# A change to a kernel

A Trainium2 kernel in raw Bass. Each change is traced through the code before it is run; then its result is given, and at the end why.

## The inputs

The reference program's inputs, by name, type and shape:

~~~text
L0_attn_x: float32 [4, 2048, 256]
L0_attn_rkv_w: float32 [1536, 256]
L0_attn_out_w: float32 [256, 512]
L0_attn_time_decay: float32 [256]
L0_attn_time_first: float32 [256]
L0_attn_time_decay_rev: float32 [256]
L0_attn_time_first_rev: float32 [256]
L0_ffn_gate_w: float32 [32, 256]
L0_ffn_gate_b: float32 [32]
L0_ffn_w1: float32 [32, 257, 1024]
L0_ffn_w2: float32 [32, 1025, 256]
L1_attn_wq: float32 [256, 256]
L1_attn_wk: float32 [256, 256]
L1_attn_wv: float32 [256, 256]
L1_ffn_router_prob: float32 [4, 512, 4]
L1_ffn_norm_w: float32 [256]
L1_ffn_norm_b: float32 [256]
L1_ffn_q_w: float32 [256, 256]
L1_ffn_q_b: float32 [256]
L1_ffn_k_w: float32 [256, 256]
L1_ffn_k_b: float32 [256]
L1_ffn_v_w: float32 [256, 256]
L1_ffn_v_b: float32 [256]
L1_ffn_o_w: float32 [256, 256]
L1_ffn_o_b: float32 [256]
~~~

## The kernel

This version passes the check below. Parts that the changes do not touch are left out, as marked.

~~~python
from contextlib import ExitStack
import concourse.bass as bass
from concourse import mybir
F32 = mybir.dt.float32
F32R = mybir.dt.float32r
ALU = mybir.AluOpType
ACT = mybir.ActivationFunctionType
AX_X = mybir.AxisListType.X
P = 128
B, T, D = 4, 2048, 256
TOK = B * T
GT = 512
J = GT // P
# ... lines 14 to 16 left out
def wait(eng, sem, value, step=None):
    if isinstance(value, int):
        if value > 0:
            eng.wait_ge(sem, value)
        return
    eng.wait_ge(sem, value)
    if step is not None:
        eng.sem_inc(step, 1)
def peeled(eng, n, body, last=False):
    body(0)
    end = n - 1 if last else n
    if end > 1:
        with eng.Fori(1, end) as i:
            body(i)
    if last:
        body(n - 1)
def following(b, e, n):
    if e + 1 < n:
        return b, e + 1
    return None if isinstance(b, int) and b == B - 1 else (b + 1, 0)
class Chain:
    def __init__(self, eng, sem, per_round, step=None):
        self.eng, self.sem, self.per, self.step = eng, sem, per_round, step
# ... lines 40 to 42 left out
    def mark(self, ins):
        self.k += 1
        assert self.k <= self.per
        ins.then_inc(self.sem, 1)
    def settle(self, apart=False):
        wait(self.eng, self.sem, self.i * self.per + self.k, self.step if apart else None)
    def link(self, ins, apart=False):
# ... lines 50 to 53 left out
class Mem:
# ... lines 55 to 60 left out
    def sb(self, name, shape, dt=F32):
        return self.ctx.enter_context(self.nc.sbuf_tensor(f"{self.tag}_{name}", shape, dt))
    def ps(self, name, shape, dt=F32):
        return self.ctx.enter_context(self.nc.psum_tensor(f"{self.tag}_{name}", shape, dt))
    def sem(self, name):
        self.sems.append(self.nc.alloc_semaphore(name=f"{self.tag}_{name}"))
        return self.sems[-1]
def group(v, g):
    if isinstance(g, int):
# ... lines 70 to 78 left out
        ins = nc.vector.bn_stats(stats[:, j, :], src[:, j, :])
    ch.link(ins, apart=True)
    for j in range(J):
        ins = nc.vector.bn_aggr(mv[:, j, :], stats[:, j, :])
# ... lines 83 to 86 left out
def ln_apply(nc, src, mv, rstd, dst):
    for j in range(J):
        ins = nc.vector.tensor_scalar(dst[:, j, :], src[:, j, :], mv[:, j, 0:1], rstd[:, j:j + 1],
                                      ALU.subtract, ALU.mult)
    return ins
def phase_norm_x(nc, x_v, ident_d, xnT_d):
    with ExitStack() as ctx:
        m = Mem(nc, ctx, "nx")
        X = [m.sb(f"X{u}", [P, J, D]) for u in range(2)]
        XN = [m.sb(f"XN{u}", [P, J, D]) for u in range(2)]
# ... lines 97 to 102 left out
        ident = m.sb("ident", [P, P])
        PT = [m.ps(f"PT{u}", [P, CC, GT]) for u in range(2)]
        loaded = [m.sem(f"loaded{u}") for u in range(2)]
        stored = [m.sem(f"stored{u}") for u in range(2)]
        const_ld, half_set, var_ready, rstd_ready, xn_ready = (m.sem(n) for n in (
            "const_ld", "half_set", "var_ready", "rstd_ready", "xn_ready"))
        turned, evac, dve_chain, pool_chain, dve_step, pool_step = (m.sem(n) for n in (
            "turned", "evac", "dve_chain", "pool_chain", "dve_step", "pool_step"))
        out_v = xnT_d.rearrange("c p (g t) -> g p c t", t=GT)
        block = ctx.enter_context(nc.Block())
        R = NG // 2
        @block.sync
        def _(sp):
            sp.dma_start(ident[:, :], ident_d).then_inc(const_ld, 16)
# ... lines 117 to 121 left out
        @block.vector
        def _(dve):
# ... lines 124 to 134 left out
        @block.gpsimd
        def _(pool):
# ... lines 137 to 147 left out
        @block.tensor
        def _(pe):
            pe.wait_ge(const_ld, 16)
            def body(i):
                for u in range(2):
# ... lines 153 to 155 left out
                    for c in range(CC):
                        for j in range(J):
                            ins = nc.tensor.transpose(PT[u][:, c, j * P:(j + 1) * P],
                                                      XN[u][:, j, c * P:(c + 1) * P], ident[:, :])
                    ins.then_inc(turned, 1)
            peeled(pe, R, body)
        @block.scalar
        def _(act):
            def body(i):
                for u in range(2):
                    g = 2 * i + u
                    wait(act, turned, g + 1)
                    wait(act, stored[u], 16 * i)
                    nc.scalar.activation(XT[u][:, :, :], PT[u][:, :, :], ACT.Copy).then_inc(evac, 1)
                    wait(act, evac, g + 1)
                    act.dma_start(group(out_v, g), XT[u][:, :, :]).then_inc(stored[u], 16)
            peeled(act, R, body)
            for u in range(2):
                act.wait_ge(stored[u], 16 * R)
def phase_attention(nc, tag, H, DH, scale, qk_d, v_d, out_d, ident_d):
    N = B * H
    NBLK = T // P
    W = 512
    NCH = T // W
    NQ = 3 * DH
    TWO = NQ + 2 <= 64
    HALVES = (0, 64) if TWO else (0,)
    VW = 32
# ... lines 184 to 254 stand in the diff
        KT = [m.sb(f"KT{u}", [P, T], F32R) for u in range(NBUF)]
        VS = [m.sb(f"VS{u}", [P, NBLK, VW]) for u in range(NBUF)]
        PB = m.sb("PB", [P, NPB, W])
        AVS = [m.sb(f"AVS{u}", [P, W]) for u in range(2)]
        NM4 = m.sb("NM4", [P, NBLK, NMX // NBLK])
        NM = m.sb("NM", [P, NBLK])
        NMF = m.sb("NMF", [NBLK, P])
        NMR = m.sb("NMR", [NBLK, 2, P], F32R)
        ident = m.sb("ident", [P, P])
        if TWO:
            O = [m.sb(f"O{u}", [P, NBLK, DH]) for u in range(2)]
            REC = [m.sb(f"REC{u}", [P, W // P, NCH]) for u in range(2)]
# ... lines 267 to 283 stand in the diff
        NLOAD = 6 * len(HALVES) + 1
        NSTORE = 1 if TWO else NCH
        block = ctx.enter_context(nc.Block())
# ... lines 287 to 297 stand in the diff
                return 16 * NLOAD * (n // NBUF + 1)
            return 16 // NBUF * NLOAD * (n - s) + 16 * NLOAD * (s // NBUF + 1)
        @block.sync
        def _(sp):
            sp.dma_start(ident[:, :], ident_d).then_inc(const_ld, 16)
# ... lines 303 to 309 stand in the diff
                        sp.dma_start(QT[u][h + k * DH:h + (k + 1) * DH, :].bitcast(F32),
                                     group(qk_d[0, part], it)).then_inc(loaded[u], 16)
                    for k, part in enumerate((0, 1, 0)):
                        sp.dma_start(KT[u][h + k * DH:h + (k + 1) * DH, :].bitcast(F32),
                                     group(qk_d[1, part], it)).then_inc(loaded[u], 16)
                sp.dma_start(VS[u][:, :, :], group(v_d, it)).then_inc(loaded[u], 16)
            def m_row(it, s):
                wait(sp, nmr_ready, it + 1, sp_step)
                for h in HALVES:
                    for a in range(2):
# ... lines 320 to 330 stand in the diff
            for it in range(3):
                load(it, it)
            m_row(0, 0)
            def window(n, s):
# ... lines 335 to 345 stand in the diff
        def _(pool):
            for u in range(NBUF):
                for h in HALVES:
                    lo = (h + NQ) // 32 * 32
                    ins = nc.gpsimd.memset(KT[u][lo:lo + 32, :].bitcast(F32), 1.0)
                ins.then_inc(preset, 1)
            if not TWO:
                pool.wait_ge(preset, NBUF)
                nc.gpsimd.memset(ONES[:, :], 1.0).then_inc(preset, 1)
            def m_parts(it, seq):
                wait(pool, mrow, 32 * len(HALVES) * it)
                wait(pool, ring_got, seq + 1, pool_step)
                nc.gpsimd.tensor_copy(NMR[:, 0, :], NMF[:, :]).then_inc(nmr_split, 1)
                wait(pool, nmr_split, it + 1)
                nc.gpsimd.tensor_tensor(NMR[:, 1, :], NMF[:, :], NMR[:, 0, :].bitcast(F32),
                                        ALU.subtract).then_inc(nmr_ready, 1)
# ... lines 362 to 383 stand in the diff
            pe.wait_ge(const_ld, 16)
            pe.wait_ge(preset, NBUF if TWO else NBUF + 1)
            def max_scores(it, s, x, seq, r):
                u = s % NBUF
                if x == 0:
# ... lines 389 to 395 stand in the diff
                ins.then_inc(ring_put, 1)
            def max_turn(it, seq, r):
                wait(pe, nm_ready, it + 1)
                wait(pe, ring_got, seq - RING + 1, pe_step)
# ... lines 400 to 494 stand in the diff
                b, c = divmod(x, NMX // NBLK)
                if x == 0:
                    wait(dve, nm_ready, it)
                wait(dve, ring_put, seq + 1)
                nc.vector.tensor_reduce(NM4[:, b, c:c + 1], MX[r][:, :, :].rearrange("p a n -> p (a n)"),
                                        AX_X, ALU.max, negate=True).then_inc(ring_got, 1)
                if x == NMX - 1:
                    wait(dve, ring_got, seq + 1)
                    nc.vector.tensor_reduce(NM[:, :], NM4[:, :, :], AX_X, ALU.min).then_inc(nm_ready, 1)
            def take_turned(it, seq, r):
# ... lines 505 to 527 stand in the diff
                wait(dve, ostored[s % 2], 8 * NSTORE * it - 8 * NSTORE * (s % 2))
                nc.vector.tensor_tensor(O[s % 2][:, :], AVS[s % 2][:, :], REC[s % 2][:, :],
                                        ALU.mult).then_inc(norm_done, 1)
            for x in range(NMX):
# ... lines 532 to 562 stand in the diff
    NU = len(UNITS)
    with ExitStack() as ctx:
        m = Mem(nc, ctx, "wkv")
        WT = m.sb("WT", [P, CC, 6 * D])
        XT = m.sb("XT", [P, CC, T])
        K, V, R = ([m.sb(f"{q}{u}", [P, TC]) for u in range(4)] for q in "KVR")
        MN, NUM, DEN = ([m.sb(f"{q}{u}", [P, TC + 1]) for u in range(2)] for q in ("MN", "NUM", "DEN"))
        E1S, E2S, E1, E2, EV, T2, Y = ([m.sb(f"{q}{u}", [P, TC]) for u in range(2)]
                                       for q in ("E1S", "E2S", "E1", "E2", "EV", "T2", "Y"))
        T1 = m.sb("T1", [P, TC])
        T3 = m.sb("T3", [P, TC])
        decay = m.sb("decay", [P, 2 * CC])
        w = m.sb("w", [P, 2 * CC])
        u_ = m.sb("u", [P, 2 * CC])
        PQ = [m.ps(f"PQ{q}", [P, TC]) for q in range(3)]
        const_ld, x_ld, w_exp, w_ready, proj, evac, mscan, dd = (m.sem(n) for n in (
            "const_ld", "x_ld", "w_exp", "w_ready", "proj", "evac", "mscan", "dd"))
        pd, relu, ex, pv, beta, chain, stored0, stored1, step = (m.sem(n) for n in (
            "pd", "relu", "ex", "pv", "beta", "chain", "stored0", "stored1", "step"))
        stored = [stored0, stored1]
        mrec = m.sem("recip")
        x_v = xnT_d.rearrange("c p (b t) -> b p c t", t=T)
        y_v = ycat_d.rearrange("q p (b t) -> b q p t", t=T)
        block = ctx.enter_context(nc.Block())
# ... lines 587 to 591 left out
        @block.sync
        def _(sp):
# ... lines 594 to 596 left out
            def store(b, n):
                dr, h, c = UNITS[n]
                yb = group(y_v, b)
                wait(sp, beta, NU * b + n + 1)
                sp.dma_start(yb[dr * CC + h, :, span(dr, c):span(dr, c) + TC],
                             Y[n % 2][:, :]).then_inc(stored[n % 2], 16)
            def body(b):
                wait(sp, proj, 3 * NU * b)
                sp.dma_start(XT[:, :, :], group(x_v, b)).then_inc(x_ld, 16)
                if not isinstance(b, int) or b > 0:
                    store(b - 1, NU - 1)
                for n in range(NU - 1):
                    store(b, n)
            peeled(sp, B, body)
            store(B - 1, NU - 1)
            for s in stored:
                sp.wait_ge(s, 16 * B * NU // 2)
        @block.tensor
        def _(pe):
            pe.wait_ge(const_ld, 48)
            def body(b):
                wait(pe, x_ld, 16 * b + 16)
                for n, (dr, h, c) in enumerate(UNITS):
# ... lines 620 to 631 left out
        @block.scalar
        def _(act):
# ... lines 634 to 636 left out
            def body(b):
                for n, (dr, h, c) in enumerate(UNITS):
# ... lines 639 to 641 left out
                    for q, (dst, f) in enumerate(((K, ACT.Copy), (V, ACT.Copy), (R, ACT.Sigmoid))):
# ... lines 643 to 654 left out
        @block.gpsimd
        def _(pool):
            def body(b):
                for n, (dr, h, c) in enumerate(UNITS):
# ... lines 659 to 669 left out
                    nc.gpsimd.tensor_tensor(EV[s][:, :], E2S[s][:, :], V[n % 4][:, :],
                                            ALU.mult).then_inc(pv, 1)
                    wait(pool, ex, 4 * g + 3)
                    nc.gpsimd.tensor_tensor(T2[s][:, :], E2[s][:, :], V[n % 4][:, :],
                                            ALU.mult).then_inc(pv, 1)
            peeled(pool, B, body)
        @block.vector
        def _(dve):
            dve.wait_ge(w_exp, 1)
            nc.vector.tensor_scalar(w[:, :], w[:, :], -1.0, None, ALU.mult).then_inc(w_ready, 1)
            dve.wait_ge(w_ready, 1)
            LINKS = 10
            def alpha(b, n):
                dr, h, c = UNITS[n]
                j, s, g = dr * CC + h, n % 2, NU * b + n
                base = 0 if isinstance(b, int) and g == 0 else LINKS * g - 9
# ... lines 686 to 696 left out
            def outputs(b, n):
                dr, h, c = UNITS[n]
                s, g = n % 2, NU * b + n
                base = LINKS * g + 2 if not (isinstance(b, int) and g == NU * B - 1) else LINKS * g + 1
                if c == 0:
                    nc.vector.memset(NUM[s][:, 0:1], 0.0).then_inc(chain, 1)
                    nc.vector.memset(DEN[s][:, 0:1], 0.0).then_inc(chain, 1)
                else:
                    nc.vector.tensor_copy(NUM[s][:, 0:1], NUM[1 - s][:, TC:TC + 1]).then_inc(chain, 1)
                    nc.vector.tensor_copy(DEN[s][:, 0:1], DEN[1 - s][:, TC:TC + 1]).then_inc(chain, 1)
                wait(dve, chain, base + 2)
                wait(dve, pv, 2 * g + 1)
                nc.vector.tensor_tensor_scan(NUM[s][:, 1:TC + 1], E1S[s][:, :], EV[s][:, :], NUM[s][:, 0:1],
                                             ALU.mult, ALU.add).then_inc(chain, 1)
                nc.vector.tensor_tensor_scan(DEN[s][:, 1:TC + 1], E1S[s][:, :], E2S[s][:, :], DEN[s][:, 0:1],
                                             ALU.mult, ALU.add).then_inc(chain, 1)
                wait(dve, ex, 4 * g + 4)
                wait(dve, chain, base + 3)
                nc.vector.tensor_tensor(T1[:, :], E1[s][:, :], NUM[s][:, 0:TC], ALU.mult).then_inc(chain, 1)
                wait(dve, chain, base + 4)
                nc.vector.tensor_tensor(T3[:, :], E1[s][:, :], DEN[s][:, 0:TC], ALU.mult).then_inc(chain, 1)
                wait(dve, pv, 2 * g + 2)
                wait(dve, chain, base + 5)
                nc.vector.tensor_tensor(T1[:, :], T1[:, :], T2[s][:, :], ALU.add).then_inc(chain, 1)
                wait(dve, chain, base + 6)
                nc.vector.tensor_tensor(T3[:, :], T3[:, :], E2[s][:, :], ALU.add).then_inc(chain, 1)
                wait(dve, chain, base + 7)
                wait(dve, evac, 3 * g + 3)
                nc.vector.tensor_tensor(T1[:, :], T1[:, :], R[n % 4][:, :], ALU.mult).then_inc(chain, 1)
                wait(dve, chain, base + 8)
                nc.vector.reciprocal(T3[:, :], T3[:, :]).then_inc(mrec, 1)
                wait(dve, mrec, g + 1)
                wait(dve, chain, base + 9)
                wait(dve, stored[s], 8 * NU * b + 16 * (n // 2))
                nc.vector.tensor_tensor(timed(Y[s][:, :], dr), T1[:, :], T3[:, :], ALU.mult).then_inc(beta, 1)
            def body(b):
                for n in range(NU):
                    alpha(b, n)
                    if n > 0:
                        outputs(b, n - 1)
                    elif not isinstance(b, int) or b > 0:
                        outputs(b - 1, NU - 1)
            peeled(dve, B, body)
            outputs(B - 1, NU - 1)
# ... lines 741 to 743 left out
def phase_rows(nc, tag, src_kind, src, x_d, xnew_d, ident_d, post_kind, post, xn_d=None):
    E4 = T // GT
    NL = 3 if post_kind == "sliced" else 2
    H, DH = (HEADS1, DH1) if post_kind == "rope" else (HEADS2, DH2)
    with ExitStack() as ctx:
        m = Mem(nc, ctx, tag)
        X = [m.sb(f"X{u}", [P, J, D]) for u in range(2)]
        XN = [m.sb(f"XN{u}", [P, J, D]) for u in range(2)]
# ... lines 752 to 756 left out
        ident = m.sb("ident", [P, P])
        PT = m.ps("PT", [P, CC, GT])
        if src_kind != "heads":
            PA = m.ps("PA", [P, J, D])
# ... lines 761 to 768 left out
        if post_kind == "gate":
# ... lines 770 to 772 left out
            PG = m.ps("PG", [EXPERTS, GT])
# ... lines 774 to 779 left out
        if post_kind == "rope":
# ... lines 781 to 784 left out
            QK = [m.ps(f"QK{u}", [P, 2 * D]) for u in range(2)]
            PV = m.ps("PV", [P, 2, D])
            PQ = m.ps("PQ", [P, GT])
        if post_kind == "sliced":
            XI = [m.sb(f"XI{u}", [P, J, D]) for u in range(2)]
# ... lines 790 to 792 left out
            PO = [m.ps(f"PO{u}", [P, CC, GT]) for u in range(2)]
            PV = m.ps("PV", [P, J, D])
        names = ("const_ld", "half_set", "vb_set", "a_done", "var", "rs", "xnew", "xn", "xi", "turned", "xt",
                 "proj", "vproj", "post_done", "v_done", "chain", "pool_chain", "ro", "qk_put", "qk_got", "hi_done",
                 "split_done", "step", "pstep", "sstep", "pe_step")
        (const_ld, half_set, vb_set, a_done, var, rs, xnew, xn_ready, xi_ready, turned, xt,
         proj, vproj, post_done, v_done, chain, pool_chain, ro, qk_put, qk_got, hi_done,
         split_done, step, pstep, sstep, pe_step) = (m.sem(n) for n in names)
        a_ld, x_ld, x_st, n_st, l_st = ([m.sem(f"{n}{u}") for u in range(2)]
# ... lines 802 to 806 left out
        LAG = 3 if post_kind == "rope" else 2
        block = ctx.enter_context(nc.Block())
        def a_tile(u, j):
            return PA[:, j, :] if src_kind != "heads" else A[u][:, :, j, :]
        def before(b, e, k=1):
            if e >= k:
                return b, e - k
            return None if isinstance(b, int) and b == 0 else (b - 1, E4 + e - k)
        def stored_by(b, e):
            return 40 * E4 * b + 80 * (e // 2)
        @block.sync
        def _(sp):
            def const(dst, ap):
                sp.dma_start(dst, ap).then_inc(const_ld, 16)
            const(ident[:, :], ident_d)
# ... lines 822 to 853 left out
            def store(b, e):
                g, u = E4 * b + e, e % 2
                wait(sp, xnew, g + 1, sstep)
                sp.dma_start(group(tokens(xnew_d), g), X[u][:, :, :]).then_inc(x_st[u], 16)
                if xn_d is not None:
                    wait(sp, xn_ready, g + 1, sstep)
                    sp.dma_start(group(tokens(xn_d), g), XN[u][:, :, :]).then_inc(n_st[u], 16)
            def store_post(b, e):
# ... lines 862 to 866 left out
                else:
                    wait(sp, split_done, 4 * g + 4, sstep)
                    qk = group(post[-2].rearrange("a l (b h) d t -> b a l (h d) t", b=B), b)
                    for a in range(2):
                        for part, tile in enumerate((HI, LO)):
                            out = qk[a, part].rearrange("(c p) t -> p c t", p=P)
# ... lines 873 to 877 left out
            def body(b):
                for e in range(E4):
                    load(b, e)
                    if before(b, e):
                        store(*before(b, e))
                        if before(b, e, LAG):
                            store_post(*before(b, e, LAG))
            peeled(sp, B, body)
            store(B - 1, E4 - 1)
            for k in range(LAG):
                store_post(B - 1, E4 - LAG + k)
# ... lines 889 to 893 left out
        @block.gpsimd
        def _(pool):
# ... lines 896 to 937 left out
        @block.tensor
        def _(pe):
            pe.wait_ge(const_ld, 16 * NCONST)
            def source(b, e):
# ... lines 942 to 945 left out
                wait(pe, xnew, g, pe_step)
# ... lines 947 to 955 left out
            def turn(b, e):
                g, u = E4 * b + e, e % 2
                S = XI if post_kind == "sliced" else XN
                wait(pe, inner, g + 1)
                wait(pe, xt, g)
                for c in range(CC):
                    for j in range(J):
                        ins = nc.tensor.transpose(PT[:, c, j * P:(j + 1) * P],
                                                  S[u][:, j, c * P:(c + 1) * P], ident[:, :])
                ins.then_inc(turned, 1)
            def project(b, e):
                g, u = E4 * b + e, e % 2
                wait(pe, xt, g + 1)
                if post_kind == "gate":
                    wait(pe, post_done, g, pe_step)
# ... lines 971 to 975 left out
                if post_kind == "rope":
                    for j in range(J):
                        t = slice(j * P, (j + 1) * P)
                        wait(pe, ro, J * g + j - 1, pe_step)
# ... lines 980 to 983 left out
                        if j % 2:
                            wait(pe, v_done, 2 * g + j // 2, pe_step)
# ... lines 986 to 996 left out
                for a in range(2):
                    wait(pe, split_done, 4 * g + 2 * a - 2, pe_step)
                    for h in range(CC):
                        for c, k in enumerate(ks):
# ... lines 1001 to 1004 left out
                wait(pe, v_done, g, pe_step)
                for j in range(J):
                    for c, k in enumerate(ks):
# ... lines 1008 to 1010 left out
            def turn_qk(b, e, k):
                g, u = E4 * b + e, e % 2
                a, c = divmod(k, CC)
                if k == 0:
                    wait(pe, post_done, J * (g + 1), pe_step)
                wait(pe, qk_got, 4 * g + k, pe_step)
                hs = slice(c * (H // CC), (c + 1) * (H // CC))
                for j in range(J):
                    ins = nc.tensor.transpose(PQ[:, j * P:(j + 1) * P], QR[u][:, j, a, hs, :], ident[:, :])
                ins.then_inc(qk_put, 1)
            def body(b):
                for e in range(E4):
                    if e == 0 and isinstance(b, int) and b == 0:
# ... lines 1024 to 1028 left out
                    turn(b, e)
            peeled(pe, B, body, last=True)
# ... lines 1031 to 1034 left out
        @block.scalar
        def _(act):
            act.wait_ge(const_ld, 16 * NCONST)
            def copy_turned(b, e):
# ... lines 1039 to 1044 left out
                nc.scalar.activation(XT[u][:, :, :], PT[:, :, :], ACT.Copy).then_inc(xt, 1)
            def post_act(b, e):
# ... lines 1047 to 1061 left out
                for k in range(4):
                    if k % 2:
                        wait(act, vproj, 2 * g + k // 2 + 1)
                        wait(act, l_st[u], stored_by(b, e))
                        nc.scalar.activation(VB[u][:, :, k - 1:k + 1, 0:DH],
                                             PV[:, :, :].rearrange("p j (h d) -> p h j d", d=DH),
                                             ACT.Copy).then_inc(v_done, 1)
                    if before(b, e):
                        take_qk(*before(b, e), k)
            def take_qk(b, e, k):
# ... lines 1072 to 1074 left out
                nc.scalar.activation(QF[k % 2][:, :], PQ[:, :], ACT.Copy).then_inc(qk_got, 1)
# ... lines 1076 to 1087 left out
        @block.vector
        def _(dve):
# ... lines 1090 to 1092 left out
            def ln(k, b, e, part, srcs, dst=None):
                r = NL * (E4 * b + e) + k
                if part == 0:
# ... lines 1096 to 1103 left out
                for j in range(J):
                    ins = nc.vector.tensor_scalar(dst[:, j, :] if len(srcs[j].shape) == 2 else
                                                  dst[:, j, :].rearrange("p (h d) -> p h d", d=DH1),
                                                  srcs[j], mv[k][:, j, 0:1],
                                                  rstd[k][:, j:j + 1], ALU.subtract, ALU.mult)
# ... lines 1109 to 1144 left out
            def body(b):
                ch.start(b)
                for e in range(E4):
# ... lines 1148 to 1153 left out
                    at = [a_tile(u, j) for j in range(J)]
# ... lines 1155 to 1188 left out
def phase_experts(nc, lg_d, xn_d, w1_d, w2_d, pick_d, ident_d, w_d, o_d):
# ... lines 1190 to 1194 left out
    with ExitStack() as ctx:
# ... lines 1196 to 1213 left out
        ident = m.sb("ident", [P, P])
# ... lines 1215 to 1221 left out
        (const_ld, lg_ld, nmax_done, zeroed, exp_done, soft, w_done, w_st, wt_put,
         wt_got, mts_done, me_done, h_put, h_got, t_put, t_got, o_put,
         o_got, o_st, xb_used, sp_step, dve_step, pe_step, act_step) = (m.sem(n) for n in names)
        w1_ld, w2_ld, x_ld = ([m.sem(f"{n}{u}") for u in range(2)] for n in ("w1_ld", "w2_ld", "x_ld"))
# ... lines 1226 to 1228 left out
        block = ctx.enter_context(nc.Block())
        def part(v, eg, k):
# ... lines 1231 to 1234 left out
        def _(sp):
# ... lines 1236 to 1241 left out
            def load(eg, u):
                wait(sp, h_put, eg - 1, sp_step)
                for k in range(4):
                    sp.dma_start(W1[u][:, k, :, :], part(w1_v, eg, k)).then_inc(w1_ld[u], 16)
                wait(sp, o_put, eg - 1, sp_step)
                for k in range(4):
                    sp.dma_start(W2[u][:, k, :, :], part(w2_v, eg, k)).then_inc(w2_ld[u], 16)
# ... lines 1249 to 1265 left out
        def _(dve):
# ... lines 1267 to 1269 left out
            dve.wait_ge(exp_done, 1)
            nc.vector.reciprocal(rtotal[:, :], total[:, :]).then_inc(soft, 1)
            dve.wait_ge(soft, 1)
            nc.vector.tensor_scalar(LG[:, :], LG[:, :], rtotal[:, 0:1], None, ALU.mult).then_inc(soft, 1)
# ... lines 1274 to 1306 left out
        def _(act):
            act.wait_ge(nmax_done, 1)
            nc.scalar.activation(LG[:, :], LG[:, :], ACT.Exp, bias=nmax[:, 0:1],
                                 accum_out=total[:, 0:1]).then_inc(exp_done, 1)
# ... lines 1311 to 1319 left out
        def _(pe):
# ... lines 1321 to 1338 left out
            def round_(eg, u, i):
                wait(pe, me_done, 2 * eg + 2, pe_step)
                wait(pe, h_got, 4 * eg, pe_step)
                wait(pe, w1_ld[u], 64 * i + 64, pe_step)
# ... lines 1343 to 1350 left out
                wait(pe, h_got, 4 * eg + 4, pe_step)
                wait(pe, t_got, eg, pe_step)
# ... lines 1353 to 1355 left out
                wait(pe, t_got, eg + 1, pe_step)
                wait(pe, o_got, 4 * eg, pe_step)
                wait(pe, w2_ld[u], 64 * i + 64, pe_step)
# ... lines 1359 to 1368 left out
def phase_out(nc, ao_d, ow_d, ob_d, xl_d, x_d, out_d):
    E4 = T // GT
    with ExitStack() as ctx:
# ... lines 1372 to 1384 left out
        (const_ld, half_set, a_done, summed, chain, var, rs, xnew,
         pool_chain, step, pstep, sstep, pe_step) = (m.sem(n) for n in names)
        a_ld, x_ld, z_ld, x_st = ([m.sem(f"{n}{u}") for u in range(2)] for n in ("a_ld", "x_ld", "z_ld", "x_st"))
        block = ctx.enter_context(nc.Block())
# ... lines 1389 to 1391 left out
        def _(sp):
# ... lines 1393 to 1411 left out
        def _(pe):
            pe.wait_ge(const_ld, 32)
            def body(b):
                for e in range(E4):
                    g, u, mm = E4 * b + e, e % 2, D >> e
                    chunks = [(c, min(P, mm - c * P)) for c in range(CC) if mm > c * P]
                    wait(pe, a_ld[u], nth(b, e), pe_step)
                    wait(pe, summed, g, pe_step)
# ... lines 1420 to 1426 left out
        def _(act):
# ... lines 1428 to 1432 left out
            def store(g, u):
                wait(act, xnew, g + 1)
                act.dma_start(group(tokens(out_d), g), X[u][:, :, :]).then_inc(x_st[u], 16)
# ... lines 1436 to 1438 left out
        def _(pool):
# ... lines 1440 to 1450 left out
        def _(dve):
# ... lines 1452 to 1471 left out
def sandwich(nc, d, out_d):
# ... lines 1473 to 1485 left out
    ident = d["ident"]
# ... lines 1487 to 1543 left out
~~~

## The check

Each version is built for the chip and then run in the instruction-level simulator with its race detector on. The run must end, and the outputs must be finite and agree with the reference within bounds. A version can fail by a data race, a semaphore race, a deadlock, NaN or inf, wrong values, a read of memory that it has not written, or a refusal by the build. The simulator fills memory that was never written with NaN and refuses most reads of bytes that still belong to an earlier tile.

## Change 1, to the kernel above

~~~diff
--- before.py
+++ after.py
@@ -184,71 +184,59 @@
     NSB = NCH * NBLK
     NPB = 36
     NBUF = 4
-    UNR = 8 if TWO else N // 2
+    NSR = 3
+    UNR = 12 if TWO else N
+    LOOPS = max(N // UNR - 2, 0)
     PAIRS = NBLK // 2
     MXW = 2 if TWO else 1
     NMX = NSB // MXW
     RING = 2 if TWO else 3
-    ITEMS = NMX + 1
-    LAG = 2
-    FIRST = 12
-    TURN_LAG = 2
-    NORM_LAG = 8
-    def slots(p):
-        out, at, buf = [], 0, p
-        while at < NSB:
-            n = min(2 - buf, NSB - at)
-            out.append((at, n, buf))
-            at, buf = at + n, 1 - buf
-        return out
-    SLOTS = [slots(p) for p in range(2)]
-    NSL = len(SLOTS[0])
-    MX_FROM = NSL * 2 // 3
-    EARLY = NMX * (NSL - MX_FROM) // NSL
-    TURN_AT = MX_FROM + 2
-    START = ITEMS + EARLY
-    def slot_with(p, block):
-        return next(i for i, (g, n, _) in enumerate(SLOTS[p]) if g <= block < g + n)
-    def value_step(p, v):
-        if TWO:
-            return max(slot_with(p, NCH * v + NCH - 1) + LAG, FIRST + v)
-        return slot_with(p, NCH * (v | 1) + NCH - 1) + LAG
-    def add_step(p, i):
-        return slot_with(p, 2 * NCH * (i + 1) - 1) + 1
-    def sum_step(p, i):
-        return value_step(p, 2 * i + 1) + 6
-    def end_step(p):
-        return value_step(p, NBLK - 1)
-    def spread(first, last, steps):
-        n = last - first
-        return [range(first + n * t // steps, first + n * (t + 1) // steps) for t in range(steps)]
-    mx_of = [(1, x) for x in spread(EARLY, NMX, MX_FROM)] + \
-            [(2, x) for x in spread(0, EARLY, NSL - MX_FROM)]
+    ITEMS = NMX + 1 + TWO
+    LAG = 3
+    MX_FROM = NSB * 2 // 3 // 2 * 2
+    EARLY = (NSB - MX_FROM) // MXW
+    TURN_AT = MX_FROM + 3
+    START = NMX + 1 + EARLY
+    def value_step(v):
+        return NCH * (v if TWO else v | 1) + NCH - 1 + LAG
+    def add_step(i):
+        return 2 * NCH * (i + 1)
+    def sum_step(i):
+        return value_step(2 * i + 1) + 8
+    END_STEP = value_step(NBLK - 1)
+    OUT_STEP = END_STEP + 3 - NSB
+    def tile_at(t):
+        if t % MXW:
+            return None
+        return (1, EARLY + t // MXW) if t < MX_FROM else (2, (t - MX_FROM) // MXW)
     def later(n, d):
         return not isinstance(n, int) or n + d < N
     def running(n, s, t):
-        out = [(n, s, t)] if t < NSL else []
+        out = [(n, s, t)]
         if not isinstance(n, int) or n > 0:
-            out.insert(0, (n - 1, s + NBUF - 1, t + NSL))
+            out.insert(0, (n - 1, s + NBUF - 1, t + NSB))
         return out
     def places(n):
         out = {}
-        for t in range(NSL):
-            ahead, tiles = mx_of[t]
-            for x in tiles if later(n, ahead) else ():
-                out["max", ahead, x] = len(out)
+        for t in range(NSB):
+            tile = tile_at(t)
+            if tile and later(n, tile[0]):
+                out["max", tile] = len(out)
+            if TWO and t == OUT_STEP and (not isinstance(n, int) or n > 0):
+                out["out", 0] = len(out)
             if t == TURN_AT and later(n, 1):
-                out["turn", 1, 0] = len(out)
+                out["turn", 0] = len(out)
         return out
     def before_window(n):
         if not isinstance(n, int):
-            return ITEMS * n + START
-        return START + ITEMS * n - (EARLY if n == N - 1 else 0)
-    def place(n, s, what, d, x):
-        k = places(n)[what, d, x]
+            return ITEMS * n + START - TWO
+        return START + (ITEMS * n - TWO if n else 0) - (EARLY if n == N - 1 else 0)
+    def place(n, s, what, x=0):
+        k = places(n)[what, x]
         if isinstance(n, int):
             return before_window(n) + k, (before_window(n) + k) % RING
-        return before_window(n) + k, (START + ITEMS * s + k) % RING
+        return before_window(n) + k, (START - TWO + ITEMS * s + k) % RING
+    TAIL = before_window(N - 1) + len(places(N - 1))
     with ExitStack() as ctx:
         m = Mem(nc, ctx, tag)
         QT = [m.sb(f"QT{u}", [P, T], F32R) for u in range(NBUF)]
@@ -267,17 +255,18 @@
         else:
             ONES = m.sb("ONES", [P, VW])
             SUM = [m.sb(f"SUM{u}", [P, NCH, W]) for u in range(2)]
+            LS = m.sb("LS", [P, W])
             O = [m.sb(f"O{u}", [P, W]) for u in range(2)]
             REC = [m.sb(f"REC{u}", [P, W]) for u in range(2)]
-        SP_ = [m.ps("S0", [P, 2, W]), m.ps("S1", [P, 1, W])]
+        SP_ = [m.ps(f"S{u}", [P, W]) for u in range(NSR)]
         MX = [m.ps(f"MX{u}", [P, MXW, W]) for u in range(RING)]
         AV = m.ps("AV", [P, W])
         if not TWO:
             L = m.ps("L", [P, W])
         const_ld, preset, ring_put, ring_got, nm_ready, nmr_split, nmr_ready, mrow = (m.sem(n) for n in (
             "const_ld", "preset", "ring_put", "ring_got", "nm_ready", "nmr_split", "nmr_ready", "mrow"))
-        s_put, exp_done, av_done, avs_ready, fo_put, rec_done, norm_done, sum_done, l_done = (m.sem(n) for n in (
-            "s_put", "exp_done", "av_done", "avs_ready", "fo_put", "rec_done", "norm_done", "sum_done", "l_done"))
+        s_put, exp_done, av_done, avs_ready, rec_done, norm_done, sum_done, l_done, ls_ready = (m.sem(n) for n in (
+            "s_put", "exp_done", "av_done", "avs_ready", "rec_done", "norm_done", "sum_done", "l_done", "ls_ready"))
         sp_step, pe_step, pool_step, dve_step = (m.sem(n) for n in ("sp_step", "pe_step", "pool_step", "dve_step"))
         loaded = [m.sem(f"loaded{u}") for u in range(NBUF)]
         ostored = [m.sem(f"ostored{u}") for u in range(2)]
@@ -287,11 +276,11 @@
         def rounds(eng, window):
             for n in range(UNR):
                 window(n, n)
-            if N > 2 * UNR:
-                with eng.Fori(1, N // UNR - 1) as r:
+            if LOOPS:
+                with eng.Fori(1, LOOPS + 1) as r:
                     for s in range(UNR):
                         window(UNR * r + s, s)
-            for n in range(N - UNR, N):
+            for n in range(UNR * (LOOPS + 1), N):
                 window(n, n)
         def loads(n, s):
             if isinstance(n, int):
@@ -303,7 +292,7 @@
             sp.wait_ge(preset, NBUF)
             def load(it, s):
                 u = s % NBUF
-                wait(sp, s_put, NSL * (it - 3), sp_step)
+                wait(sp, s_put, NSB * (it - 3), sp_step)
                 wait(sp, av_done, NBLK * (it - 3), sp_step)
                 for h in HALVES:
                     for k, part in enumerate((0, 0, 1)):
@@ -320,11 +309,12 @@
                         row = h + NQ + a
                         sp.dma_start(QT[s % NBUF][row:row + 1, :].bitcast(F32),
                                      NMR[:, a, :].bitcast(F32)).then_inc(mrow, 16)
-            def store(it, s):
-                wait(sp, norm_done, it + 1, sp_step)
+            def store(it, s, seq):
                 if TWO:
+                    wait(sp, ring_got, seq + 1, sp_step)
                     sp.dma_start(group(out_d, it), O[s % 2][:, :, :]).then_inc(ostored[s % 2], 16)
                     return
+                wait(sp, norm_done, it + 1, sp_step)
                 for c in range(NCH):
                     sp.dma_start(group(out_d, it)[:, c * W:(c + 1) * W],
                                  O[s % 2][c * DH:(c + 1) * DH, :]).then_inc(ostored[s % 2], 16)
@@ -335,11 +325,11 @@
                 if later(n, 3):
                     load(n + 3, s + 3)
                 if not isinstance(n, int) or n > 0:
-                    store(n - 1, s + NBUF - 1)
+                    store(n - 1, s + NBUF - 1, place(n, s, "out")[0] if TWO else None)
                 if later(n, 1):
                     m_row(n + 1, s + 1)
             rounds(sp, window)
-            store(N - 1, N - 1)
+            store(N - 1, N - 1, TAIL)
             for u in range(2):
                 sp.wait_ge(ostored[u], 16 * NSTORE * (N // 2))
         @block.gpsimd
@@ -362,22 +352,22 @@
             def add(it, s, i):
                 a, b = 2 * NCH * i % NPB, NCH * (2 * i + 1) % NPB
                 wait(pool, l_done, PAIRS * it + i - 1)
-                wait(pool, exp_done, NSL * it + slot_with(s % 2, 2 * NCH * (i + 1) - 1) + 1)
+                wait(pool, exp_done, NSB * it + 2 * NCH * (i + 1))
                 nc.gpsimd.tensor_tensor(SUM[i % 2][:, :, :], PB[:, a:a + NCH, :],
                                         PB[:, b:b + NCH, :], ALU.add).then_inc(sum_done, 1)
             m_parts(0, NMX)
             def adds(n, s, t):
                 for i in range(PAIRS):
-                    if not TWO and add_step(s % 2, i) == t:
+                    if not TWO and add_step(i) == t:
                         add(n, s, i)
             def window(n, s):
-                for t in range(NSL):
+                for t in range(NSB):
                     for unit in running(n, s, t):
                         adds(*unit)
                     if t == TURN_AT and later(n, 1):
-                        m_parts(n + 1, place(n, s, "turn", 1, 0)[0])
+                        m_parts(n + 1, place(n, s, "turn")[0])
             rounds(pool, window)
-            for t in range(NSL, 2 * NSL):
+            for t in range(NSB, 2 * NSB):
                 adds(N - 1, N - 1, t)
         @block.tensor
         def _(pe):
@@ -389,7 +379,7 @@
                     wait(pe, loaded[u], loads(it, s))
                 wait(pe, ring_got, seq - RING + 1)
                 b, c = divmod(x * MXW, T // W)
-                for a in range(MXW):
+                for a in reversed(range(MXW)):
                     h = 64 * a
                     ins = nc.tensor.matmul(MX[r][:, a, :], QT[u][h:h + NQ, b * P:(b + 1) * P],
                                            KT[u][h:h + NQ, (c + a) * W:(c + a + 1) * W], start=True, stop=True)
@@ -400,95 +390,96 @@
                 nc.tensor.transpose(MX[r][0:NBLK, 0, 0:P], NM[:, :], ident[:, :]).then_inc(ring_put, 1)
             def scores(it, s, t):
                 u = s % NBUF
-                g, n, buf = SLOTS[s % 2][t]
+                kb, c = divmod(t, NCH)
+                h = HALVES[t % len(HALVES)]
                 if t == 0:
                     wait(pe, mrow, 32 * len(HALVES) * (it + 1))
-                wait(pe, exp_done, NSL * it + t - 1)
-                for a in range(n):
-                    kb, c = divmod(g + a, NCH)
-                    h = 64 * a if TWO else 0
-                    ins = nc.tensor.matmul(SP_[buf][:, a, :], KT[u][h:h + NQ + 2, kb * P:(kb + 1) * P],
-                                           QT[u][h:h + NQ + 2, c * W:(c + 1) * W], start=True, stop=True)
-                ins.then_inc(s_put, 1)
+                wait(pe, exp_done, NSB * it + t - NSR + 1)
+                nc.tensor.matmul(SP_[(NSB * s + t) % NSR][:, :], KT[u][h:h + NQ + 2, kb * P:(kb + 1) * P],
+                                 QT[u][h:h + NQ + 2, c * W:(c + 1) * W], start=True, stop=True).then_inc(s_put, 1)
             def values(it, s, kb):
                 if kb == 0:
-                    wait(pe, norm_done if TWO else avs_ready, it)
-                wait(pe, exp_done, NSL * it + slot_with(s % 2, NCH * kb + NCH - 1) + 1)
+                    wait(pe, avs_ready, it)
+                wait(pe, exp_done, NSB * it + NCH * (kb + 1))
                 for c in range(NCH):
                     ins = nc.tensor.matmul(AV[c * VW:(c + 1) * VW, :], VS[s % NBUF][:, kb, :],
                                            PB[:, (NCH * kb + c) % NPB, :], start=(kb == 0), stop=(kb == NBLK - 1))
                 ins.then_inc(av_done, 1)
             def sums(it, s, i):
                 if i == 0:
-                    wait(pe, rec_done, NCH * it)
+                    wait(pe, ls_ready, it)
                 wait(pe, sum_done, PAIRS * it + i + 1)
                 for c in range(NCH):
                     ins = nc.tensor.matmul(L[c * VW:(c + 1) * VW, :], ONES[:, :], SUM[i % 2][:, c, :],
                                            start=(i == 0), stop=(i == PAIRS - 1))
                 ins.then_inc(l_done, 1)
-            def turn_values(it, s):
+            def turn_values(it, s, seq, r):
                 wait(pe, avs_ready, it + 1, pe_step)
+                wait(pe, ring_got, seq - RING + 1, pe_step)
                 for j in range(W // P):
-                    ins = nc.tensor.transpose(AV[:, j * P:(j + 1) * P], AVS[s % 2][:, j * P:(j + 1) * P], ident[:, :])
-                ins.then_inc(fo_put, 1)
+                    ins = nc.tensor.transpose(MX[r][:, 0, j * P:(j + 1) * P], AVS[s % 2][:, j * P:(j + 1) * P],
+                                              ident[:, :])
+                ins.then_inc(ring_put, 1)
             for x in range(NMX):
                 max_scores(0, 0, x, x, x % RING)
             max_turn(0, NMX, NMX % RING)
             for x in range(EARLY):
-                max_scores(1, 1, x, ITEMS + x, (ITEMS + x) % RING)
+                max_scores(1, 1, x, NMX + 1 + x, (NMX + 1 + x) % RING)
             def outputs(n, s, t):
-                p = s % 2
                 for kb in range(NBLK):
-                    if value_step(p, kb) == t:
+                    if value_step(kb) == t:
                         values(n, s, kb)
-                if TWO:
-                    if end_step(p) + TURN_LAG == t:
-                        turn_values(n, s)
-                    return
-                for i in range(PAIRS):
-                    if sum_step(p, i) == t:
+                for i in range(0 if TWO else PAIRS):
+                    if sum_step(i) == t:
                         sums(n, s, i)
             def window(n, s):
-                for t in range(NSL):
-                    ahead, tiles = mx_of[t]
-                    if later(n, ahead) and not TWO:
-                        for x in tiles[:1]:
-                            max_scores(n + ahead, s + ahead, x, *place(n, s, "max", ahead, x))
+                for t in range(NSB):
                     scores(n, s, t)
-                    if later(n, ahead):
-                        for x in tiles if TWO else tiles[1:]:
-                            max_scores(n + ahead, s + ahead, x, *place(n, s, "max", ahead, x))
+                    tile = tile_at(t)
+                    if tile and later(n, tile[0]):
+                        max_scores(n + tile[0], s + tile[0], tile[1], *place(n, s, "max", tile))
                     for unit in running(n, s, t):
                         outputs(*unit)
+                    if TWO and t == OUT_STEP and (not isinstance(n, int) or n > 0):
+                        turn_values(n - 1, s + NBUF - 1, *place(n, s, "out"))
                     if t == TURN_AT and later(n, 1):
-                        max_turn(n + 1, *place(n, s, "turn", 1, 0))
+                        max_turn(n + 1, *place(n, s, "turn"))
             rounds(pe, window)
-            for t in range(NSL, 2 * NSL):
+            for t in range(NSB, 2 * NSB):
                 outputs(N - 1, N - 1, t)
+            if TWO:
+                turn_values(N - 1, N - 1, TAIL, TAIL % RING)
         @block.scalar
         def _(act):
             def exps(it, s, t):
-                g, n, buf = SLOTS[s % 2][t]
-                last = g + n - 1
-                old, of = (last - NPB, it) if last >= NPB else (last + (NSB - 1 - last) // NPB * NPB, it - 1)
+                old, of = (t - NPB, it) if t >= NPB else (t + (NSB - 1 - t) // NPB * NPB, it - 1)
                 wait(act, av_done, NBLK * of + old // NCH + 1)
                 if not TWO:
                     wait(act, sum_done, PAIRS * of + old // (2 * NCH) + 1)
-                wait(act, s_put, NSL * it + t + 1)
-                nc.scalar.activation(PB[:, g % NPB:g % NPB + n, :], SP_[buf][:, 0:n, :],
+                wait(act, s_put, NSB * it + t + 1)
+                nc.scalar.activation(PB[:, t % NPB, :], SP_[(NSB * s + t) % NSR][:, :],
                                      ACT.Exp, scale=scale).then_inc(exp_done, 1)
             def put_values(it, s):
-                wait(act, fo_put if TWO else norm_done, it - 1)
+                if not TWO:
+                    wait(act, norm_done, it - 1)
                 wait(act, av_done, NBLK * (it + 1))
                 nc.scalar.activation(AVS[s % 2][:, :], AV[:, :], ACT.Copy).then_inc(avs_ready, 1)
+            def put_sums(it):
+                wait(act, rec_done, NCH * it)
+                wait(act, l_done, PAIRS * (it + 1))
+                nc.scalar.activation(LS[:, :], L[:, :], ACT.Copy).then_inc(ls_ready, 1)
             def window(n, s):
-                for t in range(NSL):
+                for t in range(NSB):
                     exps(n, s, t)
                     for it, s_, t_ in running(n, s, t):
-                        if end_step(s_ % 2) == t_:
+                        if END_STEP == t_:
                             put_values(it, s_)
+                        if not TWO and sum_step(PAIRS - 1) + 1 == t_:
+                            put_sums(it)
             rounds(act, window)
             put_values(N - 1, N - 1)
+            if not TWO:
+                put_sums(N - 1)
         @block.vector
         def _(dve):
             def maxima(it, x, seq, r):
@@ -505,23 +496,22 @@
                 wait(dve, ring_put, seq + 1)
                 wait(dve, nmr_ready, it)
                 nc.vector.tensor_copy(NMF[:, :], MX[r][0:NBLK, 0, 0:P]).then_inc(ring_got, 1)
-            def normalise_turned(it, s):
-                FO = AV[:, :].rearrange("p (j c d) -> p j c d", j=W // P, c=NCH)
+            def normalise_turned(it, s, seq, r):
+                FO = MX[r][:, 0, :].rearrange("p (j c d) -> p j c d", j=W // P, c=NCH)
                 out = O[s % 2][:, :, :].rearrange("p (c j) d -> p j c d", c=NCH)
-                wait(dve, norm_done, it - 1)
-                wait(dve, fo_put, it + 1)
+                wait(dve, ring_put, seq + 1)
                 nc.vector.reciprocal(REC[s % 2][:, :, :], FO[:, :, :, DH]).then_inc(rec_done, 1)
                 wait(dve, rec_done, it + 1)
                 wait(dve, ostored[s % 2], 8 * NSTORE * it - 8 * NSTORE * (s % 2))
                 nc.vector.tensor_tensor(out, FO[:, :, :, 0:DH],
                                         REC[s % 2][:, :, :].to_broadcast([P, W // P, NCH, DH]),
-                                        ALU.mult).then_inc(norm_done, 1)
+                                        ALU.mult).then_inc(ring_got, 1)
             def invert(it, s, q):
                 if q == 0:
                     wait(dve, norm_done, it - 1)
-                    wait(dve, l_done, PAIRS * (it + 1))
+                    wait(dve, ls_ready, it + 1)
                 part = slice(q * W // NCH, (q + 1) * W // NCH)
-                nc.vector.reciprocal(REC[s % 2][:, part], L[:, part]).then_inc(rec_done, 1)
+                nc.vector.reciprocal(REC[s % 2][:, part], LS[:, part]).then_inc(rec_done, 1)
             def normalise(it, s):
                 wait(dve, rec_done, NCH * (it + 1))
                 wait(dve, avs_ready, it + 1)
@@ -532,31 +522,31 @@
                 maxima(0, x, x, x % RING)
             take_turned(0, NMX, NMX % RING)
             for x in range(EARLY):
-                maxima(1, x, ITEMS + x, (ITEMS + x) % RING)
+                maxima(1, x, NMX + 1 + x, (NMX + 1 + x) % RING)
             def outputs(n, s, t):
-                p = s % 2
-                if TWO:
-                    if end_step(p) + NORM_LAG == t:
-                        normalise_turned(n, s)
-                    return
                 for q in range(NCH):
-                    if sum_step(p, PAIRS - 1) + 2 + q == t:
+                    if sum_step(PAIRS - 1) + 3 + 2 * q == t:
                         invert(n, s, q)
-                if sum_step(p, PAIRS - 1) + NCH + 2 == t:
+                if sum_step(PAIRS - 1) + 3 + 2 * NCH == t:
                     normalise(n, s)
             def window(n, s):
-                for t in range(NSL):
-                    ahead, tiles = mx_of[t]
-                    if later(n, ahead):
-                        for x in tiles:
-                            maxima(n + ahead, x, *place(n, s, "max", ahead, x))
-                    for unit in running(n, s, t):
-                        outputs(*unit)
+                for t in range(NSB):
+                    tile = tile_at(t)
+                    if tile and later(n, tile[0]):
+                        maxima(n + tile[0], tile[1], *place(n, s, "max", tile))
+                    if not TWO:
+                        for unit in running(n, s, t):
+                            outputs(*unit)
+                    if TWO and t == OUT_STEP and (not isinstance(n, int) or n > 0):
+                        normalise_turned(n - 1, s + NBUF - 1, *place(n, s, "out"))
                     if t == TURN_AT and later(n, 1):
-                        take_turned(n + 1, *place(n, s, "turn", 1, 0))
+                        take_turned(n + 1, *place(n, s, "turn"))
             rounds(dve, window)
-            for t in range(NSL, 2 * NSL):
-                outputs(N - 1, N - 1, t)
+            if TWO:
+                normalise_turned(N - 1, N - 1, TAIL, TAIL % RING)
+            else:
+                for t in range(NSB, 2 * NSB):
+                    outputs(N - 1, N - 1, t)
 def phase_wkv(nc, xnT_d, wT_d, decay_d, first_d, ycat_d):
     TC = 1024
     UNITS = [(dr, h, c) for dr in range(2) for h in range(CC) for c in range(T // TC)]
~~~

### Trace

1. Hunks in order.
- Constants: `NSR = 3`, UNR 12 or N, `LOOPS`, ITEMS, `tile_at`, steps, `places`, `before_window`, `place`, `TAIL`.
- Tensors: new `LS`; three one-bank S tiles. `fo_put` leaves, `ls_ready` enters.
- `rounds`: new loop bounds.
- SP: NSB replaces NSL; the TWO store waits on `ring_got`.
- Pool: waits in units of blocks.
- PE: reversed halves, one score matmul per step, transposes into MX, `sums` waits on `ls_ready`.
- ACT: one block per exp; `put_sums`; the TWO wait in `put_values` goes.
- DVE: `normalise_turned` reads MX and increments `ring_got`; `invert` reads LS.

2. Sizes. T=2048 gives NBLK=16, NCH=4, NSB=64. VW=32 and `O[c * DH...]` fit DH=32 without TWO (H=8, N=32); TWO fits DH=16 (NQ=48, H=16, N=64). The HEADS lines are left out, but D=256 agrees with this. PSUM with TWO: S 3 + MX 2×2 + AV 1 = 8 banks. Without: 3+3+1+1 = 8. SBUF without TWO is about 177 KiB including LS, clear of 208.

3. Do the windows cover every n? TWO: LOOPS = 64//12-2 = 3; n=0..11, then `Fori(1, 4)` gives 12..47, then 48..63. Without TWO: UNR=32, LOOPS=max(-1,0)=0, n=0..31, then an empty range. In the loop, buffers go by s: 12 is a multiple of 4 and 2, and 64·12=768 is a multiple of 3, so `(NSB * s + t) % NSR` agrees with the true position. `loads` adds 4·NLOAD·(n-s), right for a multiple of 4.

4. Tile numbers. MX_FROM=42. TWO: EARLY=11; even t=0..40 gives tiles 11..31 of n+1, and t=42..62 gives 0..10 of n+2. Without: EARLY=22, tiles 22..63 and then 0..21. All are covered once.

5. Does the ring numbering hold at the ends? TWO: START=44. Window 0 holds 32 tiles and one turn, 33 items; `before_window(1)` = 44+34-1 = 77. Window 1 adds "out" at OUT_STEP=5: 34 items, and `before_window(2)` = 111. Window 62 lacks 11 tiles, which `EARLY if n == N - 1` subtracts. Window 63 has only "out", so TAIL is one past it. For loop n: 34n+43, slot (43+34s+k)%2; 34·12 is even. Without TWO each window up to 29 has 65 items and `before_window(n)` = 87+65n up to n=30. PE and DVE take max, out, turn in the same order as `places`, each with one put and one got, so `seq - RING + 1` protects the slot.

6. S banks. Scores t waits for exp_done 64·it+t-2, that is exp t-3, the bank's last reader. At t=0 of the next window it is exp 61, and (64-3) has the same bank. t and t+3 come from different row tiles with TWO, but the exp wait already stands behind s_put of the earlier one. Neighbouring scores use other banks. The reversed max pair writes two distinct banks, and its increment is on the last matmul; the Trainium skill's TensorE page says matmuls complete in program order. Operands at partitions 0 and 64 carry both copies of Q, K and the max rows, through HALVES.

7. PB reuse. t=36 replaces 0 (kb 0, issued at step 6 or 10). Next window t=0 replaces 36 (kb 9, step 42); t=27 replaces 63 (kb 15, step 66, t=2); t=28 replaces 28. Each av wait is for something PE issued earlier. Without TWO, add i waits for exps 8(i+1) and l_done 8it+i-1. Sums i-2 is at step 8i+2, before any exp needs add i (exp 36+8i for i up to 3). The tail of PE and Pool to 127 holds values 66, sums 66 and 74, add 64.

8. AVS with TWO: `put_values` lost its wait. Can it overwrite AVS[s%2] while PE turns item it-2? It waits for av_done 16(it+1), increments that PE makes after that turn, at window it-1 step 5. Also the turn's ring_put is taken by DVE, whose ring_got PE later waits on before those values. The order is real. AV itself is held for the next item by `wait(pe, avs_ready, it)`.

9. REC and O with TWO: the norm_done wait is gone. REC[s%2] was read by the multiply of it-2 in window it-1. At t=40 of window it, `maxima` for x=31 makes `wait(dve, ring_got, seq + 1)`, beyond that multiply. So the reciprocal in window it+1 is ordered; for item 63 in the tail, window 62's last max at t=40 stands between. The new reciprocal's own reader waits for `rec_done` it+1. O waits for ostored: 8it or 8it-8, the exact number of earlier stores in that buffer. SP stores after ring_got seq+1, which the multiply itself increments; in the tail TAIL+1.

10. Is the turned layout right? The transpose j places AVS[c·32+d, j·128+p] at MX[p, 0, j·128+c·32+d], just as FO splits it; index DH is the denominator column as before. All 512 columns are written. Only one PSUM input enters each vector instruction.

11. Step 5 ordering: ACT puts AV after exp 2 of the new window; PE scores 5 needs exp 2 only, then turn waits avs_ready n. ACT's put needs values 15 at PE t=2. No cycle. DVE's wait for ring_put follows PE's order, and ostored of n-3 was issued in SP window n-2.

12. LS. Sums 7 is at step 74, `put_sums` at 75 (t=11), sums 0 of the next item at 18 behind ls_ready, inverts at 77, 79, 81, 83, normalise at 85. `put_sums` waits rec_done 4·it, freeing LS; invert q=0 waits ls_ready it+1 and norm_done it-1 for REC. ACT at 75 needs PE t=10, which needs exp 7. The last item runs in each tail, DVE to 127.

13. Loads. Load n+3 reuses buffer n-1: s_put 64n and av_done 16n cover its readers. Max tiles of n+2 at t=42 use a load issued in window n-1. `maxima` x=0 of n+2 waits nm_ready n+2, given at t=40 or 41; turn at 45 follows it. SP's later m_row is needed only in the next window, so waiting for the out store first makes no cycle.

14. Weighing. No count, slot or wait came out wrong. The riskiest access is the ACT overwrite of AVS without its old wait, closed by `wait(act, av_done, NBLK * (it + 1))`; next is REC, closed by the ring_got wait in `maxima`. What remains is the race detector's view of such indirect orders and the left-out lines. The forecast is a pass.

Verdict before the run: it passes the check (chance of passing: 83 in 100).

### Result

The version passed the check. It also gave the right result on a Trainium2 chip.

## Why change 1 passed

A near version deadlocked:

~~~text
DeadlockException: Deadlock detected!
simulate(): machine quiescent with 10 timeline(s) still parked — deadlock:
  Core 0: PE waits for DVE, DVE waits for PE.
  The program has branches, so an instruction said to be still to come may never run.
  Core 0: PE is stuck at I-40984 (EventSemaphore, just before kernel.py:412): at2_rec_done (Sem112) is 3 and must be >= 4. DVE I-61154 (Reciprocal, kernel.py:505) would add 1, but comes 1 instruction after I-61153, where DVE is stuck; 124 more instructions would add to it.
[cut]
~~~

From that version to this one (the hunks that bear on the fault; one other is left out):

~~~diff
--- before.py
+++ after.py
@@ -256,4 +256,5 @@
             ONES = m.sb("ONES", [P, VW])
             SUM = [m.sb(f"SUM{u}", [P, NCH, W]) for u in range(2)]
+            LS = m.sb("LS", [P, W])
             O = [m.sb(f"O{u}", [P, W]) for u in range(2)]
             REC = [m.sb(f"REC{u}", [P, W]) for u in range(2)]
@@ -407,5 +408,5 @@
             def sums(it, s, i):
                 if i == 0:
-                    wait(pe, rec_done, NCH * it)
+                    wait(pe, ls_ready, it)
                 wait(pe, sum_done, PAIRS * it + i + 1)
                 for c in range(NCH):
@@ -464,4 +465,8 @@
                 wait(act, av_done, NBLK * (it + 1))
                 nc.scalar.activation(AVS[s % 2][:, :], AV[:, :], ACT.Copy).then_inc(avs_ready, 1)
+            def put_sums(it):
+                wait(act, rec_done, NCH * it)
+                wait(act, l_done, PAIRS * (it + 1))
+                nc.scalar.activation(LS[:, :], L[:, :], ACT.Copy).then_inc(ls_ready, 1)
             def window(n, s):
                 for t in range(NSB):
@@ -470,6 +475,10 @@
                         if END_STEP == t_:
                             put_values(it, s_)
+                        if not TWO and sum_step(PAIRS - 1) + 1 == t_:
+                            put_sums(it)
             rounds(act, window)
             put_values(N - 1, N - 1)
+            if not TWO:
+                put_sums(N - 1)
         @block.vector
         def _(dve):
@@ -501,7 +510,7 @@
                 if q == 0:
                     wait(dve, norm_done, it - 1)
-                    wait(dve, l_done, PAIRS * (it + 1))
+                    wait(dve, ls_ready, it + 1)
                 part = slice(q * W // NCH, (q + 1) * W // NCH)
-                nc.vector.reciprocal(REC[s % 2][:, part], L[:, part]).then_inc(rec_done, 1)
+                nc.vector.reciprocal(REC[s % 2][:, part], LS[:, part]).then_inc(rec_done, 1)
             def normalise(it, s):
                 wait(dve, rec_done, NCH * (it + 1))
~~~

The tightest place is the reuse of `L`, in the form without TWO. `sum_step(0)` is 10 + 8 = 18 and `sum_step(7)` is 66 + 8 = 74. The inverts of an item therefore fall at 77, 79, 81 and 83: t = 13, 15, 17 and 19 of the next window. PE opens the next item's sums at t=18.

In the near version that opening made `wait(pe, rec_done, NCH * it)`. For item 1 it needs 4 and finds 3, as the message prints. The fourth reciprocal stands behind the `maxima` of t=19 in DVE's order. That one waits for a `ring_put` which PE gives only after its step 18. The message puts the Reciprocal one instruction after DVE's stop, at I-61153; that this stop is the t=19 tile's wait is likely, from the code.

Here PE makes `wait(pe, ls_ready, it)`. ACT meets it with `put_sums` at step 75, t=11, once `l_done` arrives from PE's t=10. The inverts read `LS`, so their late end no longer holds PE. `put_sums` waits `rec_done` only for the item before, whose last invert stood at t=19 a window earlier. The rule, from the code: a wait must not need an increment that its engine's own later step unlocks.

The trace in hindsight. The forecast was right. Step 12 decided it: sums 7 at 74, `put_sums` at 75, sums 0 at 18 behind `ls_ready`, inverts at 77 to 83; all recount correctly. It did not set 83 (t=19) against 18, so it never said which cycle the copy breaks, and step 14 ranked AVS and REC as riskiest instead. Step 2 inferred the head counts from left-out lines, and step 10 took the denominator column as before. The pass settles the race detector's view of the indirect orders, which step 14 left open. The chip run shows a right result, though it does not prove every order.

To carry over. When release of a PSUM accumulator moves between engines in a stepped pipeline, compare the step of the last releasing instruction with the step of the first reuse. Then check whether the releasing engine must first wait for something the reusing engine issues later.
